# A change to a kernel

A Trainium2 kernel in raw Bass. Each change is traced through the code before it is run; then its result is given, and at the end why.

## The inputs

From the reference program:

~~~python
kernel_name = 'mk_seq_preln_d1_jaxref_r8_a25073'
_drawn_inputs = setup_inputs
def setup_inputs(seed: int=0):
    np.random.seed(seed)
    _w = jnp.asarray
    def _L0_attn_setup():
        import jax, jax.numpy as jnp
        import numpy as np
        N_HEADS = 16
        N_KV_HEADS = 4
        HEAD_DIM = 128
        D_MODEL = 256
        SINK = 4
        WINDOW = 32
        B, T = (2, 256)
        def _sink_window_mask(t: int) -> jnp.ndarray:
            pos = jnp.arange(t)
            q = pos[:, None]
            k = pos[None, :]
            return (k <= q) & ((k < SINK) | (k >= q - WINDOW + 1))
        def _masked_softmax(scores: jnp.ndarray, mask: jnp.ndarray) -> jnp.ndarray:
            floor = jnp.finfo(scores.dtype).min
            ms = jnp.where(mask, scores, floor)
            row_max = jnp.max(ms, axis=-1, keepdims=True)
            row_max = jnp.where(jnp.isfinite(row_max), row_max, jnp.zeros_like(row_max))
            ex = jnp.exp(ms - row_max) * mask.astype(scores.dtype)
            denom = jnp.maximum(jnp.sum(ex, axis=-1, keepdims=True), 1e-09)
            return ex / denom
        key = jax.random.key(seed)
        k0, k1, k2, k3, k4 = jax.random.split(key, 5)
        s = 1.0 / np.sqrt(D_MODEL)
        return {'x': jax.random.normal(k0, (B, T, D_MODEL), dtype=jnp.float32), 'wq': jax.random.normal(k1, (N_HEADS * HEAD_DIM, D_MODEL), dtype=jnp.float32) * s, 'wk': jax.random.normal(k2, (N_KV_HEADS * HEAD_DIM, D_MODEL), dtype=jnp.float32) * s, 'wv': jax.random.normal(k3, (N_KV_HEADS * HEAD_DIM, D_MODEL), dtype=jnp.float32) * s, 'wo': jax.random.normal(k4, (D_MODEL, N_HEADS * HEAD_DIM), dtype=jnp.float32) * s}
    _L0_attn_in = _L0_attn_setup()
    def _L0_ffn_setup():
        import jax, jax.numpy as jnp
        import numpy as np
        QMAX = 127.0
        QMIN = -128.0
        key = jax.random.key(seed)
        k1, k2, k3 = jax.random.split(key, 3)
        B, N, D, O = (4, 512, 256, 256)
        x = jax.random.normal(k1, (B, N, D), dtype=jnp.float32)
        weight = jax.random.normal(k2, (O, D), dtype=jnp.float32)
        bias = jax.random.normal(k3, (O,), dtype=jnp.float32)
        return {'x': x, 'weight': weight, 'bias': bias}
    _L0_ffn_in = _L0_ffn_setup()
    _d = {'L0_attn_x': _L0_attn_in['x'], 'L0_attn_wq': _L0_attn_in['wq'], 'L0_attn_wk': _L0_attn_in['wk'], 'L0_attn_wv': _L0_attn_in['wv'], 'L0_attn_wo': _L0_attn_in['wo'], 'L0_ffn_weight': _L0_ffn_in['weight'], 'L0_ffn_bias': _L0_ffn_in['bias']}
    _x0 = _d['L0_attn_x']
    _d['L0_attn_x'] = jax.random.normal(jax.random.fold_in(jax.random.key(seed), 1), (16, 256, 256), dtype=_x0.dtype)
    del _x0
    return _d
def setup_inputs(seed=0):
    import zlib
    import numpy as np
    out = dict(_drawn_inputs(seed))
    spreads = {}
    factors = {}
    for name, (base, spread) in spreads.items():
        noise = np.random.default_rng([zlib.crc32(name.encode()), seed]).standard_normal(out[name].shape)
        drawn = base * np.exp(spread * noise) if base else spread * noise
        out[name] = jnp.asarray(drawn.astype(out[name].dtype))
    for name, factor in factors.items():
        out[name] = (out[name] * factor).astype(out[name].dtype)
    return out
~~~

## The kernel

This version passes the check below. Parts that the changes do not touch are left out, as marked.

~~~python
from contextlib import ExitStack
import concourse.bass as bass
from concourse import mybir
F32 = mybir.dt.float32
F16 = mybir.dt.float16
BF16 = mybir.dt.bfloat16
I32 = mybir.dt.int32
ALU = mybir.AluOpType
ACT = mybir.ActivationFunctionType
AX = mybir.AxisListType
B, T, D = 16, 256, 256
H, KV, HD = 16, 4, 128
NT = 9
STEP, WIN, KEYS = 28, 32, 64
P_UP = 32768.0
MAGIC = 12582912.0
NU = B * KV
CHUNKS = [(0, 8), (8, 9)]
PAIRS = [(0, 0), (0, 1), (1, 0)]
BANK_Q = (0, 1)
BANK_S = (2, 3)
BANK_PT, BANK_KV = 2, 3
BANK_O = (4, 5)
BANK_F = 6
BANK_OUT = 7
KV_TILE = ((0, 0), (1, 0), (1, 1), (0, 1))
def q0_of(s):
    return 0 if s == 0 else STEP * s + 4
# ... lines 29 to 44 left out
WINDOW_COPIES = 2 * len(window_pieces()) + 2
def build(nc, x_d, wq_d, wk_d, wv_d, wo_d, wf_d, bias_d, mask_d, idh_d, idb_d, idf_d, out_d):
    with ExitStack() as ctx:
        def sb(name, shape, dt):
            return ctx.enter_context(nc.sbuf_tensor(name, shape, dt))
        def sem(name):
            return ctx.enter_context(nc.semaphore(name))
        X = sb("X", [128, 2 * B, D], F32)
        WqT = sb("WqT", [128, 2, 2, H * HD], F16)
        WkT = sb("WkT", [128, 2, 2, KV * HD], F16)
# ... lines 55 to 65 left out
        wo32 = pool16[:, :].bitcast(F32).rearrange("p (g n) -> p g n", g=KV)
# ... lines 67 to 94 left out
        VW = [VW0[:, :, :, :],
# ... lines 96 to 101 left out
        E = sb("E", [128, 2, NT, KEYS], F32)
        Pn = small[:, :, 0:NT * KEYS].rearrange("p u (s k) -> p u s k", k=KEYS)
        PP = sb("PP", [128, 2, NT, 2, KEYS], F16)
        PT = sb("PT", [128, 2, 1024], F16)
        OT = pool16[:, 0:4096].rearrange("p (u l h t) -> p u l h t", u=2, l=2, h=4)
# ... lines 107 to 116 left out
        ps = ctx.enter_context(nc.psum_tensor("ps", [128, 8, 512], F32))
        banks = [ps[:, i, :] for i in range(8)]
        def half(i, dt):
            return banks[i].bitcast(dt)
# ... lines 121 to 132 left out
        peak, w_h, ln_h = sem("peak"), sem("w_h"), sem("ln_h")
        k_h, v_h, q_h, expd = sem("k_h"), sem("v_h"), sem("q_h"), sem("expd")
        p_h, o_h = sem("p_h"), sem("o_h")
        cst_ok, ln_st, ln_xn, xt_ok = sem("cst_ok"), sem("ln_st"), sem("ln_xn"), sem("xt_ok")
        am_s = sem("am_s")
        w_s, w_l, w_mo, osc_ok, esc_ok = sem("w_s"), sem("w_l"), sem("w_mo"), sem("osc_ok"), sem("esc_ok")
        k_l, v_l, q_l = sem("k_l"), sem("v_l"), sem("q_l")
        s_m, s_mx, p_r = sem("s_m"), sem("s_mx"), sem("p_r")
# ... lines 141 to 143 left out
        f_t, f_y, f_z, wf_s, p_dve = sem("f_t"), sem("f_y"), sem("f_z"), sem("wf_s"), sem("p_dve")
        z_ok, ld_z = sem("z_ok"), sem("ld_z")
# ... lines 146 to 148 left out
        W_ORDER = ("k", "v", "q0", "q1", "q2", "q3", "o0", "o1", "o2", "o3")
        L_ORDER = ("k", "q0", "v", "q1", "q2", "q3", "o0", "o1", "o2", "o3")
        def w_at(name, j):
            return 2 * W_ORDER.index(name) + j + 1
        def l_at(name, j=1):
            return 2 * L_ORDER.index(name) + j + 1
        W_BANKS = {"k": (4, 5), "v": (6, 7), "q0": (0, 1), "q1": (4, 5), "q2": (4, 5), "q3": (4, 5),
                   "o0": (6, 1), "o1": (6, 1), "o2": (6, 1), "o3": (6, 1)}
        W_INTO = {"k": (WkT, 0, 4), "v": (WvT, 0, 5), "q0": (WqT, 0, 0), "q1": (WqT, 512, 1),
                  "q2": (WqT, 1024, 2), "q3": (WqT, 1536, 3)}
        def w_halves(name, j):
# ... lines 160 to 166 left out
        def w_bank(name, j):
            return banks[W_BANKS[name][j]][:, :].rearrange("p (k r) -> p k r", k=2)
        SETS = {"kv": (0, 4, 6, 2), "q0": (1, 0, 1, 3), "q": (2, 1, 4, 6), "o": (3, 6, 7, None)}
        def am_bank(name):
            return banks[BANK_OUT if name == "o" else BANK_S[0]]
# ... lines 172 to 179 left out
            dst = [bass.AP(Qs, ((p * 2 + l) * NT * 128) + 64 * f, [[4 * NT * 128, 128], [32, 2], [128, NT], [1, 32]])
                   for l in range(2)]
            return src, dst
        def k_views(b, f):
            src = bass.AP(ps, 512 * BANK_KV, [[4096, 128], [256, 2], [STEP, 8], [1, KEYS - 4]])
            snk = bass.AP(ps, 512 * BANK_KV, [[4096, 128], [256, 2], [0, 8], [1, 4]])
            return src, snk, [Kw[:, b % 2, 2 * f:2 * f + 2, l] for l in range(2)]
        def v_bank(b, t):
            return {(0, 0): 6, (0, 1): 7, (1, 1): 6}.get((b, t), BANK_KV)
        def o_view(j):
            return banks[BANK_O[j]][:, :].rearrange("p (h q) -> p h q", h=4), slice(128 * j, 128 * j + 128)
        def o_h_at(u, j):
            return 2 * (u - (u > NU - 3)) + j + 1
        def at(lag, t):
            return (t - lag) // KV if t >= lag and (t - lag) % KV == 0 and (t - lag) // KV < B else None
        block = ctx.enter_context(nc.Block())
# ... lines 196 to 249 left out
        def _(pe):
            def w_transpose(name, src, js=(0, 1)):
                for j in js:
                    for n in range(4):
                        if name[0] == "o":
                            piece = src[:, (n % 2) * 512 + (2 * j + n // 2) * 128:(n % 2) * 512 + (2 * j + n // 2) * 128 + 128]
                        else:
                            piece = src[:, (2 * j + n % 2) * D + (n // 2) * 128:(2 * j + n % 2) * D + (n // 2) * 128 + 128]
                        t = pe.transpose(banks[W_BANKS[name][j]][:, n * 128:n * 128 + 128], piece, idf[:, :])
                    t.then_inc(w_ps, 1)
# ... lines 260 to 268 left out
            def maxima_out(name):
                n, c0, c1, _ = SETS[name]
                m = c1 - c0
                pe.wait_ge(am_s, 2 * n + 2)
                pe.matmul(am_bank(name)[:, 128:128 + m], ones[0:m, :], dg[0:m, 0:m], start=True, stop=True).then_inc(am_ps, 1)
            def wo_transpose(g):
                pe.wait_ge(ld_o[g], 16)
                if g == 1:
                    pe.wait_ge(v_l, 4)
                elif g:
                    pe.wait_ge(w_l, l_at(f"o{g - 1}", 0))
                w_transpose(f"o{g}", wo32[:, g, :], (0,))
                pe.wait_ge(q_l, 2 * (g + 2) + 2)
                w_transpose(f"o{g}", wo32[:, g, :], (1,))
            def x_transpose(b):
                pe.wait_ge(ln_l, b + 1)
                if b == 1:
                    pe.wait_ge(v_l, 1)
                elif b == 2:
                    pe.wait_ge(w_l, l_at("o2", 0))
                elif b == 3:
                    pe.wait_ge(wf_s, 13)
                elif b > 3:
                    pe.wait_ge(f_y, 2 * (b - 3))
                i = BANK_KV if b == 0 else BANK_F
                v = half(i, F16).rearrange("p (k l t) -> p k l t", k=2, l=2)
                for k in range(2):
                    for l in range(2):
                        for t in range(2):
                            a = pe.transpose(v[:, k, l, t * 128:t * 128 + 128], xhl[:, t, l, k * 128:k * 128 + 128], idh[:, :])
                a.then_inc(xt_ps, 1)
            def k_fill(b, f):
                for j in range(2):
                    g = 2 * f + j
                    n = 0
                    for k in range(2):
                        for wl, xl in PAIRS:
                            n += 1
                            a = pe.matmul(banks[BANK_KV][:, j * 256:j * 256 + 256], WkT[:, k, wl, g * 128:g * 128 + 128],
                                          xT[:, b % 2, k, xl, :], start=(n == 1), stop=(n == 6))
                a.then_inc(k_ps, 1)
            def v_fill(b, t):
                n = 0
                for k in range(2):
                    for xl, wl in PAIRS:
                        n += 1
                        a = pe.matmul(banks[v_bank(b, t)][:, :], xT[:, b % 2, k, xl, t * 128:t * 128 + 128], WvT[:, k, wl, :],
                                      start=(n == 1), stop=(n == 6))
                a.then_inc(v_ps, 1)
            def q_fill(u, f):
                b, g = divmod(u, KV)
                if u:
                    pe.wait_ge(q_l, 2 * (u - 1) + f + 1)
                if b == 0:
                    pe.wait_ge(w_l, l_at(f"q{g}"))
                if f == 1 and 3 <= u <= 6:
                    pe.wait_ge(w_l, l_at(f"o{u - 3}"))
                if f == 0 and g == 0:
                    pe.wait_ge(xt_ok, b + 1)
                if f == 0 and u == 9:
                    pe.wait_ge(wf_s, 14)
                for j in range(2):
                    h = 4 * g + 2 * f + j
                    n = 0
                    for k in range(2):
                        for wl, xl in PAIRS:
                            n += 1
                            a = pe.matmul(banks[BANK_Q[f]][:, j * 256:j * 256 + 256], WqT[:, k, wl, h * 128:h * 128 + 128],
                                          xT[:, b % 2, k, xl, :], start=(n == 1), stop=(n == 6))
                a.then_inc(q_ps, 1)
            def scores(u):
                b, g = divmod(u, KV)
                p = u % 2
                pe.wait_ge(q_l, 2 * u + 2)
                if g in (0, 2):
                    pe.wait_ge(k_l, 2 * b + g // 2 + 1)
                for c, (s0, s1) in enumerate(CHUNKS):
                    if c == 0 and u == 0:
                        pe.wait_ge(w_s, S_Q)
                    elif c == 0 and u == NU - 1:
                        pe.wait_ge(s_m, u)
                    elif c == 0 and u > 1:
                        pe.wait_ge(pt_ok, u - 1)
                    if c == 1 and u == 0:
                        pe.wait_ge(k_l, 1)
                    if c == 1 and u > 0:
                        kv_free(u - 1)
                    for s in range(s0, s1):
                        w = max(s - 1, 0)
                        for n, (ql, kl) in enumerate(PAIRS):
                            a = pe.matmul(banks[BANK_S[c]][:, (s - s0) * KEYS:(s - s0 + 1) * KEYS],
                                          Qs[:, p, ql, s * 128:s * 128 + 128], Kw[:, b % 2, g, kl, w, :],
                                          start=(n == 0), stop=(n == 2))
                    a.then_inc(s_ps, 1)
            def kv_free(t):
                if t < 3:
                    pe.wait_ge((k_l, k_l, v_l)[t], (2, 3, 3)[t])
                elif t // KV + 1 < B:
                    kind, n = KV_TILE[t % KV]
                    pe.wait_ge(v_l if kind else k_l, 2 * (t // KV + 1) + n + 1)
                else:
                    pe.wait_ge(s_m, t + 1)
            def kv_fill(t):
                b, g = divmod(t, KV)
                pe.wait_ge(s_m, t + 1)
                if t == 0:
                    k_fill(0, 1)
                elif t == 1:
                    pe.wait_ge(xt_ok, 2)
                    k_fill(1, 0)
                elif t == 2:
                    v_fill(1, 0)
                    pe.wait_ge(w_l, l_at("o0", 0))
                    v_fill(1, 1)
                else:
                    if g == 0:
                        pe.wait_ge(xt_ok, b + 2)
                    kind, n = KV_TILE[g]
                    (v_fill if kind else k_fill)(b + 1, n)
            def p_transpose(u):
                p = u % 2
                pe.wait_ge(p_l, u + 1) if u < NU - 1 else pe.wait_ge(p_dve, 2)
                if u < NU - 2:
                    pe.wait_ge(s_m, u + 2 if u < NU - 3 else NU)
                else:
                    pe.wait_ge(pt_ok, u)
                v = half(BANK_PT, F16).rearrange("p (h q) -> p h q", h=4)
                for s in reversed(range(NT)):
                    a = pe.transpose(v[:, :, STEP * s:STEP * s + 32], PP[:, p, s].rearrange("p l k -> p (l k)"), idh[:, :])
                a.then_inc(pt_ps, 1)
            def pv(u, j):
                b, g = divmod(u, KV)
                if j == 0:
                    pe.wait_ge(pt_ok, u + 1)
                    if g == 0:
                        pe.wait_ge(vw[b % 2], 16 * WINDOW_COPIES * (b // 2 + 1))
                        if b == 0:
                            pe.wait_ge(z_ok, 1)
                        if b == 1:
                            pe.wait_ge(ld_z, 16)
                if u:
                    pe.wait_ge(o_l, 2 * u + j - 1)
                for s, c0, c1 in output_pieces(j):
                    w = max(s - 1, 0)
                    o = banks[BANK_O[j]][:, :].rearrange("p (h q) -> p h q", h=4)[:, :, c0 - 128 * j:c1 - 128 * j]
                    pt = PT[:, u % 2].rearrange("p (h q) -> p h q", h=4)[:, :, c0:c1]
                    pe.matmul(o, VW[b % 2][:, w, 0, g * 128:g * 128 + 128], pt, start=True, stop=False)
                    a = pe.matmul(o, VW[b % 2][:, w, 1, g * 128:g * 128 + 128], pt, start=False, stop=True)
                a.then_inc(o_ps, 1)
            def out_proj(u, h0=0, h1=4):
                b, g = divmod(u, KV)
                p = u % 2
                if h0 == 0:
                    pe.wait_ge(o_l, 2 * u + 2)
                    if b == 0:
                        pe.wait_ge(w_l, l_at(f"o{g}"))
                    if g == 0 and b:
                        pe.wait_ge(f_x2, b)
# ... lines 427 to 435 left out
                    a.then_inc(out_ps, 1)
            def ffn_t(b):
                pe.wait_ge(f_xq, b + 1)
                if b:
                    pe.wait_ge(f_y, 2 * b)
                v = half(BANK_F, BF16)[:, 0:512].rearrange("p (k t) -> p k t", k=2)
                for k in range(2):
                    for t in range(2):
                        a = pe.transpose(v[:, k, t * 128:t * 128 + 128], xq[:, t, k * 128:k * 128 + 128], idb[:, :])
                a.then_inc(ft_ps, 1)
            def ffn_mm(b):
                pe.wait_ge(f_t, b + 1)
                if b == 0:
                    pe.wait_ge(wf_s, 13)
                for t in range(2):
                    for k in range(2):
                        a = pe.matmul(banks[BANK_F][:, t * 256:t * 256 + 256], xqT[:, k, t * 128:t * 128 + 128],
                                      WfT[:, k, :], start=(k == 0), stop=(k == 1))
                a.then_inc(fm_ps, 1)
            def ffn_weights():
                v = half(BANK_F, BF16)[:, 0:512].rearrange("p (k o) -> p k o", k=2)
                pe.wait_ge(wf_s, 12)
                pe.wait_ge(ld_idb, 16)
                for k in range(2):
                    for t in range(2):
                        a = pe.transpose(v[:, k, t * 128:t * 128 + 128], wfi[:, t, k * 128:k * 128 + 128], idb[:, :])
                a.then_inc(wf_ps, 1)
                pe.wait_ge(q_l, 2 * 8 + 1)
                pe.matmul(banks[0][:, 0:256], ones[:, :], diag[:, :, :].rearrange("p t o -> p (t o)"),
                          start=True, stop=True).then_inc(wf_ps, 1)
            pe.wait_ge(ld_idf, 16)
# ... lines 467 to 486 left out
            w_transpose("q1", big[:, 1, :])
            pe.wait_ge(w_l, l_at("v"))
            v_fill(0, 0)
            v_fill(0, 1)
            for t in range(NU - 2):
                b, g = divmod(t, KV)
                back, more = t > 1, b + 1 < B
                last, mm = at(9, t), at(10, t)
                scores(t)
                if more and g == 0:
                    x_transpose(b + 1)
                if t == 1:
                    pe.wait_ge(v_l, 2)
                    columns_up("o")
                q_fill(t + 1, 0)
                if back:
                    pv(t - 2, 0)
                    pv(t - 2, 1)
                if mm is not None:
                    ffn_mm(mm)
                if t == 1:
                    maxima_out("o")
                q_fill(t + 1, 1)
                if t < 2:
                    pe.wait_ge(w_l, l_at(f"q{t + 1}"))
                    pe.wait_ge(ld_q[t + 2], 16)
                    w_transpose(f"q{t + 2}", big[:, t + 2, :])
                if t == 7:
                    ffn_weights()
                if more:
                    kv_fill(t)
                if last is not None:
                    ffn_t(last)
                if t > 0:
                    p_transpose(t - 1)
                if back:
                    if t == 2:
# ... lines 524 to 530 left out
            q_fill(u + 1, 1)
            pv(u - 2, 0)
            pv(u - 2, 1)
            ffn_mm(B - 3)
            scores(u + 1)
            p_transpose(u - 1)
            out_proj(u - 2)
            pv(u - 1, 0)
            pv(u - 1, 1)
            p_transpose(u)
            out_proj(u - 1, 0, 2)
# ... lines 542 to 554 left out
        def _(act):
            def weight_sum(n, dst, src, loaded):
                act.wait_ge(loaded, 16)
                if n:
                    act.wait_ge(peak, n)
                act.activation(mag[:, :], src, ACT.Abs, accum_out=dst).then_inc(peak, 1)
            def w_high(name):
                for j in range(2):
                    hi, _, c = w_halves(name, j)
                    act.wait_ge(w_ps, w_at(name, j))
                    act.wait_ge(w_s, {4: S_KV, 5: S_KV, 0: S_Q0, 6: S_O}.get(c, S_Q))
                    act.activation(hi, w_bank(name, j), ACT.Copy, scale=up[:, c:c + 1]).then_inc(w_h, 1)
            def ln_split(b):
                act.wait_ge(ln_xn, 2 * b + 2)
                if b:
                    act.wait_ge(xt_ps, b)
                act.activation(xhl[:, :, 0, :], xn[:, :, :], ACT.Copy).then_inc(ln_h, 1)
            def k_high(b, f):
                src, snk, dst = k_views(b, f)
                act.wait_ge(k_ps, 2 * b + f + 1)
                act.activation(dst[0][:, :, :, 4:KEYS], src, ACT.Copy)
                act.activation(dst[0][:, :, :, 0:4], snk, ACT.Copy).then_inc(k_h, 1)
            def v_high(b, t):
# ... lines 578 to 580 left out
                act.activation(Vn[:, t, 0, :], banks[v_bank(b, t)][:, :], ACT.Copy).then_inc(v_h, 1)
            def q_high(u, f):
                src, dst = q_views(u % 2, f)
                act.wait_ge(q_ps, 2 * u + f + 1)
                act.activation(dst[0], src, ACT.Copy).then_inc(q_h, 1)
            def exps(u):
                p = u % 2
                act.wait_ge(s_d, u + 1)
                if u == 0:
                    act.wait_ge(esc_ok, 1)
                act.activation(E[:, p], Sm[:, p], ACT.Exp, scale=esc[:, u % KV:u % KV + 1]).then_inc(expd, 1)
            def x_evac(b):
                act.wait_ge(xt_ps, b + 1)
                act.activation(xT[:, b % 2].rearrange("p k l t -> p (k l t)"),
                               half(BANK_KV if b == 0 else BANK_F, F16), ACT.Copy).then_inc(xt_ok, 1)
            def pt_evac(u):
                act.wait_ge(pt_ps, u + 1)
                act.activation(PT[:, u % 2], half(BANK_PT, F16), ACT.Copy).then_inc(pt_ok, 1)
            def ffn_t_evac(b):
                act.wait_ge(ft_ps, b + 1)
                if b:
                    act.wait_ge(fm_ps, b)
                act.activation(xqT[:, :, :], half(BANK_F, BF16)[:, 0:512].rearrange("p (k t) -> p k t", k=2),
                               ACT.Copy).then_inc(f_t, 1)
            def p_high(u):
                p = u % 2
                if u < NU - 1:
                    act.wait_ge(p_n, u + 1)
                else:
                    act.wait_ge(p_dve, 1)
                if u > 1:
                    act.wait_ge(pt_ps, u - 1)
                act.activation(PP[:, p, :, 0, :], Pn[:, p], ACT.Copy).then_inc(p_h, 1)
            def o_high(u, j):
                src, cols = o_view(j)
                act.wait_ge(o_ps, 2 * u + j + 1)
                if j == 0 and u > 1:
                    act.wait_ge(out_ps, u - 1)
                act.activation(OT[:, u % 2, 0, :, cols], src, ACT.Copy, scale=1.0 / P_UP).then_inc(o_h, 1)
# ... lines 620 to 638 left out
            for t in range(NU - 2):
                b, g = divmod(t, KV)
                before, back, more, last = t > 0, t > 1, b + 1 < B, at(9, t)
                if more and g == 0:
                    x_evac(b + 1)
                q_high(t + 1, 0)
                if back:
                    o_high(t - 2, 0)
                    o_high(t - 2, 1)
                if before:
                    p_high(t - 1)
                exps(t)
                q_high(t + 1, 1)
                if t == 0:
                    w_high("q2")
                if t == 1:
                    w_high("q3")
                if t == 2 or (g == 1 and t > 1 and b + 2 < B):
                    ln_split(b + 2)
                if t == 0:
                    k_high(0, 1)
                elif t == 1:
# ... lines 661 to 664 left out
                elif more:
                    kind, n = KV_TILE[g]
                    (v_high if kind else k_high)(b + 1, n)
                if last is not None:
                    ffn_t_evac(last)
                if before:
                    pt_evac(t - 1)
                if t == 0:
                    for n in range(1, KV):
                        weight_sum(6 + n, amo[:, n:n + 1], wo32[:, n, :], ld_o[n])
                if 1 <= t <= 4:
# ... lines 676 to 696 left out
        def _(dve):
            def ln_stats(b):
                p = b % 2
                dve.wait_ge(ld_x[b], 16)
                for t in range(2):
                    dve.bn_stats(st[:, p, t, :], X[:, 2 * b + t, :]).then_inc(ln_st, 1)
                    dve.wait_ge(ln_st, 4 * b + 2 * t + 1)
                    dve.bn_aggr(mv[:, p, t, :], st[:, p, t, :]).then_inc(ln_st, 1)
# ... lines 705 to 712 left out
            def k_low(b, f):
                src, snk, dst = k_views(b, f)
                dve.wait_ge(k_h, 2 * b + f + 1)
                dve.tensor_tensor(dst[1][:, :, :, 4:KEYS], src, dst[0][:, :, :, 4:KEYS], ALU.subtract)
                dve.tensor_tensor(dst[1][:, :, :, 0:4], snk, dst[0][:, :, :, 0:4], ALU.subtract).then_inc(k_l, 1)
            def v_low(b, t):
                dve.wait_ge(v_h, 2 * b + t + 1)
                dve.tensor_tensor(Vn[:, t, 1, :], banks[v_bank(b, t)][:, :], Vn[:, t, 0, :], ALU.subtract).then_inc(v_l, 1)
            def q_low(u, f):
                src, dst = q_views(u % 2, f)
                dve.wait_ge(q_h, 2 * u + f + 1)
                dve.tensor_tensor(dst[1], src, dst[0], ALU.subtract).then_inc(q_l, 1)
# ... lines 725 to 733 left out
            def probs(u):
                p = u % 2
                dve.wait_ge(expd, u + 1)
                dve.tensor_reduce(sm[:, p, :], E[:, p], AX.X, ALU.add).then_inc(p_r, 1)
                dve.wait_ge(p_r, 3 * u + 1)
                dve.tensor_scalar(sg[:, p, :], sm[:, p, :], 1e-9, 1.0 / P_UP, ALU.max, ALU.mult).then_inc(p_r, 1)
                dve.wait_ge(p_r, 3 * u + 2)
                dve.reciprocal(rr[:, p, :], sg[:, p, :]).then_inc(p_r, 1)
            def o_high(u, j):
                src, cols = o_view(j)
                dve.wait_ge(o_ps, 2 * u + j + 1)
                if j == 0:
                    dve.wait_ge(out_ps, u - 1)
                dve.tensor_scalar(OT[:, u % 2, 0, :, cols], src, 1.0 / P_UP, None, ALU.mult).then_inc(o_h2, 1)
            def o_low(u, j):
                src, cols = o_view(j)
                if u == NU - 3:
                    dve.wait_ge(o_h2, j + 1)
                else:
                    dve.wait_ge(o_h, o_h_at(u, j))
                dve.scalar_tensor_tensor(OT[:, u % 2, 1, :, cols], src, 1.0 / P_UP, OT[:, u % 2, 0, :, cols],
                                         ALU.mult, ALU.subtract).then_inc(o_l, 1)
            def ffn_residual(b):
                x2 = X[:, 2 * b:2 * b + 2, :]
                dve.wait_ge(out_ps, KV * b + 4)
                if b == 0:
                    dve.wait_ge(osc_ok, 1)
                dve.scalar_tensor_tensor(x2, banks[BANK_OUT][:, :].rearrange("p (t d) -> p t d", t=2), osc[:, 0:1],
                                         x2, ALU.mult, ALU.add).then_inc(f_x2, 1)
            def ffn_stats(b):
                dve.wait_ge(f_x2, b + 1)
                for t in range(2):
                    dve.bn_stats(st2[:, t, :], X[:, 2 * b + t, :]).then_inc(f_st, 1)
                    dve.wait_ge(f_st, 4 * b + 2 * t + 1)
                    dve.bn_aggr(mv2[:, t, :], st2[:, t, :]).then_inc(f_st, 1)
# ... lines 769 to 787 left out
            def ffn_out(b):
                dve.wait_ge(fm_ps, b + 1)
                if b:
                    dve.wait_ge(f_o, 2 * b - 1)
                for t in range(2):
                    dve.scalar_tensor_tensor(y[:, t, :], banks[BANK_F][:, t * 256:t * 256 + 256], fx[:, 2 + t:3 + t],
                                             wsrow[:, :], ALU.mult, ALU.mult).then_inc(f_y, 1)
                    if b == B - 1:
                        dve.wait_ge(f_y, 2 * b + t + 1)
                        dve.wait_ge(f_xb, 1)
                        dve.tensor_tensor(yo[:, b % 2, t, :], yo[:, b % 2, t, :], y[:, t, :], ALU.add).then_inc(f_z, 1)
            def maxima(name):
                n, c0, c1, _ = SETS[name]
                m = c1 - c0
                dve.wait_ge(am_ps, 2 * n + 1)
                dve.tensor_reduce(top[0:m, :], am_bank(name)[0:m, 0:128], AX.X, ALU.max).then_inc(am_s, 1)
                dve.wait_ge(am_s, 2 * n + 1)
                dve.tensor_scalar(dg[0:m, 0:m], idf[0:m, 0:m], top[0:m, 0:1], None, ALU.mult).then_inc(am_s, 1)
# ... lines 806 to 817 left out
            def w_low(name):
                for j in range(2):
                    hi, lo, c = w_halves(name, j)
                    dve.wait_ge(w_h, w_at(name, j))
                    dve.scalar_tensor_tensor(lo, w_bank(name, j), up[:, c:c + 1], hi, ALU.mult, ALU.subtract).then_inc(w_l, 1)
# ... lines 823 to 847 left out
            def ffn_weights():
                dve.wait_ge(wf_ps, 1)
                dve.tensor_copy(WfT[:, :, :], half(BANK_F, BF16)[:, 0:512].rearrange("p (k o) -> p k o", k=2)).then_inc(wf_s, 1)
                dve.wait_ge(wf_ps, 2)
                dve.tensor_copy(wsrow[:, :], banks[0][:, 0:256]).then_inc(wf_s, 1)
# ... lines 853 to 876 left out
            for t in range(NU - 2):
# ... lines 878 to 885 left out
                    dve.wait_ge(peak, 10)
                    dve.tensor_reduce(am[:, 6:7], amo[:, :], AX.X, ALU.max).then_inc(w_mo, 1)
                    maxima("o")
                q_low(t + 1, 0)
                if t == 1:
                    scales("o")
                    dve.wait_ge(w_s, S_O)
                    dve.tensor_tensor(osc[:, :], dn[:, 5:6], dn[:, 6:7], ALU.mult).then_inc(osc_ok, 1)
                if done is not None:
                    ffn_residual(done)
                if back:
                    o_low(t - 2, 0)
                    o_low(t - 2, 1)
                probs(t)
                q_low(t + 1, 1)
                if t == 0:
                    w_low("q2")
                if t == 1:
                    w_low("q3")
                if done is not None:
                    ffn_stats(done)
                if norm is not None:
                    ffn_norm(norm)
# ... lines 909 to 911 left out
                    ln_stats(b + 2)
                if t == 2 or (g == 1 and t > 1 and b + 2 < B):
                    ln_norm(b + 2)
                if mm is not None:
                    ffn_out(mm)
                if t == 5:
                    ffn_weight_scale()
                if t == 6:
                    ffn_weight_round()
                if t == 7:
                    ffn_weights()
                if t == 0:
                    k_low(0, 1)
                elif t == 1:
                    k_low(1, 0)
                elif t == 2:
                    v_low(1, 0)
                    v_low(1, 1)
                elif more:
                    kind, n = KV_TILE[g]
                    (v_low if kind else k_low)(b + 1, n)
                if 1 <= t <= 4:
                    w_low(f"o{t - 1}")
            u = NU - 2
# ... lines 936 to 939 left out
                o_low(u - 2, j)
            probs(u)
            q_low(u + 1, 1)
            ffn_out(B - 3)
            ffn_stats(B - 2)
            s_max(u + 1)
            for j in range(2):
                o_high(u - 1, j)
                o_low(u - 1, j)
            probs(u + 1)
            p = (u + 1) % 2
            dve.wait_ge(p_r, 3 * NU)
            dve.wait_ge(p_l, NU - 2)
            dve.tensor_tensor(Pn[:, p], E[:, p], rr[:, p, :].unsqueeze(2).to_broadcast([128, NT, KEYS]),
                              ALU.mult).then_inc(p_dve, 1)
            dve.wait_ge(p_h, NU)
            dve.tensor_tensor(PP[:, p, :, 1, :], Pn[:, p], PP[:, p, :, 0, :], ALU.subtract).then_inc(p_dve, 1)
            ffn_norm(B - 2)
# ... lines 958 to 969 left out
        def _(pool):
            def ln_rstd(b):
                p = b % 2
                pool.wait_ge(ln_st, 4 * b + 4)
                pool.tensor_tensor(rs[:, p, :, 1], mv[:, p, :, 1], cst[:, 0:2], ALU.add).then_inc(ln_rs, 1)
                pool.wait_ge(ln_rs, 2 * b + 1)
                pool.tensor_tensor(rs[:, p, :, 0], rs[:, p, :, 1], cst[:, 2:4], ALU.pow).then_inc(ln_rs, 1)
            def ln_low(b):
                pool.wait_ge(ln_h, b + 1)
                pool.tensor_tensor(xhl[:, :, 1, :], xn[:, :, :], xhl[:, :, 0, :], ALU.subtract).then_inc(ln_l, 1)
            def f_rstd(b):
                pool.wait_ge(f_st, 4 * b + 4)
                pool.tensor_tensor(rs2[:, :, 1], mv2[:, :, 1], cst[:, 0:2], ALU.add).then_inc(f_rs, 1)
                pool.wait_ge(f_rs, 2 * b + 1)
                pool.tensor_tensor(rs2[:, :, 0], rs2[:, :, 1], cst[:, 2:4], ALU.pow).then_inc(f_rs, 1)
            def s_shift(u):
                p = u % 2
                pool.wait_ge(s_mx, u + 1)
                pool.tensor_tensor(Sm[:, p], Sm[:, p], mx[:, p, :].unsqueeze(2).to_broadcast([128, NT, KEYS]),
                                   ALU.subtract).then_inc(s_d, 1)
            def p_norm(u):
                p = u % 2
                pool.wait_ge(p_r, 3 * u + 3)
                if u > 1:
                    pool.wait_ge(p_l, u - 1)
                pool.tensor_tensor(Pn[:, p], E[:, p], rr[:, p, :].unsqueeze(2).to_broadcast([128, NT, KEYS]),
                                   ALU.mult).then_inc(p_n, 1)
            def p_low(u):
                p = u % 2
                pool.wait_ge(p_h, u + 1)
                pool.tensor_tensor(PP[:, p, :, 1, :], Pn[:, p], PP[:, p, :, 0, :], ALU.subtract).then_inc(p_l, 1)
# ... lines 1001 to 1005 left out
            def ffn_store(b):
                pool.wait_ge(f_y, 2 * b + 2)
                add_bias(b, y[:, :, :]).then_inc(f_o, 1)
                pool.wait_ge(f_o, 2 * b + 1)
                pool.tensor_tensor(yo[:, b % 2], yo[:, b % 2], X[:, 2 * b:2 * b + 2, :], ALU.add).then_inc(f_o, 1)
# ... lines 1011 to 1015 left out
            for t in range(NU - 2):
                b, g = divmod(t, KV)
                done, kept = at(6, t), at(11, t)
                if t:
                    p_norm(t - 1)
                s_shift(t)
                if t:
                    p_low(t - 1)
                if kept is not None:
                    ffn_store(kept)
                if t == 3 or (g == 2 and t > 2 and b + 2 < B):
                    ln_low(b + 2)
                if done is not None:
                    f_rstd(done)
                if g == 0 and b + 2 < B:
                    ln_rstd(b + 2)
            p_norm(NU - 3)
            s_shift(NU - 2)
            p_low(NU - 3)
            ffn_store(B - 3)
            f_rstd(B - 2)
            s_shift(NU - 1)
# ... lines 1038 to 1054 left out
_INS = ["L0_attn_x", "L0_attn_wq", "L0_attn_wk", "L0_attn_wv", "L0_attn_wo", "L0_ffn_weight", "L0_ffn_bias"]
def kernel(**inputs):
# ... lines 1057 to 1066 left out
    for name, a, dt in given:
        arrays[f"in_{name}"] = a
        args.append(nc.dram_tensor(f"in_{name}", a.shape, dt, kind="ExternalInput").ap())
    args.append(nc.dram_tensor("out_0", (B, T, D), F32, kind="ExternalOutput").ap())
# ... lines 1071 to 1074 left out
~~~

## The check

Each version is built for the chip and then run in the instruction-level simulator with its race detector on. The run must end, and the outputs must be finite and agree with the reference within bounds. A version can fail by a data race, a semaphore race, a deadlock, NaN or inf, wrong values, a read of memory that it has not written, or a refusal by the build. The simulator fills memory that was never written with NaN and refuses most reads of bytes that still belong to an earlier tile.

## Change 1, to the kernel above

~~~diff
--- before.py
+++ after.py
@@ -19,9 +19,10 @@
 PAIRS = [(0, 0), (0, 1), (1, 0)]
 BANK_Q = (0, 1)
 BANK_S = (2, 3)
-BANK_PT, BANK_KV = 2, 3
+BANK_PT = 2
+BANK_F = 3
 BANK_O = (4, 5)
-BANK_F = 6
+BANK_KV = 6
 BANK_OUT = 7
 KV_TILE = ((0, 0), (1, 0), (1, 1), (0, 1))
 def q0_of(s):
@@ -153,7 +154,7 @@
         def l_at(name, j=1):
             return 2 * L_ORDER.index(name) + j + 1
         W_BANKS = {"k": (4, 5), "v": (6, 7), "q0": (0, 1), "q1": (4, 5), "q2": (4, 5), "q3": (4, 5),
-                   "o0": (6, 1), "o1": (6, 1), "o2": (6, 1), "o3": (6, 1)}
+                   "o0": (0, 1), "o1": (0, 1), "o2": (0, 1), "o3": (0, 1)}
         W_INTO = {"k": (WkT, 0, 4), "v": (WvT, 0, 5), "q0": (WqT, 0, 0), "q1": (WqT, 512, 1),
                   "q2": (WqT, 1024, 2), "q3": (WqT, 1536, 3)}
         def w_halves(name, j):
@@ -180,12 +181,14 @@
             dst = [bass.AP(Qs, ((p * 2 + l) * NT * 128) + 64 * f, [[4 * NT * 128, 128], [32, 2], [128, NT], [1, 32]])
                    for l in range(2)]
             return src, dst
+        def k_bank(b, f):
+            return BANK_F if (b, f) == (0, 0) else BANK_KV
         def k_views(b, f):
-            src = bass.AP(ps, 512 * BANK_KV, [[4096, 128], [256, 2], [STEP, 8], [1, KEYS - 4]])
-            snk = bass.AP(ps, 512 * BANK_KV, [[4096, 128], [256, 2], [0, 8], [1, 4]])
+            src = bass.AP(ps, 512 * k_bank(b, f), [[4096, 128], [256, 2], [STEP, 8], [1, KEYS - 4]])
+            snk = bass.AP(ps, 512 * k_bank(b, f), [[4096, 128], [256, 2], [0, 8], [1, 4]])
             return src, snk, [Kw[:, b % 2, 2 * f:2 * f + 2, l] for l in range(2)]
         def v_bank(b, t):
-            return {(0, 0): 6, (0, 1): 7, (1, 1): 6}.get((b, t), BANK_KV)
+            return {(0, 1): BANK_OUT, (1, 1): BANK_F}.get((b, t), BANK_KV)
         def o_view(j):
             return banks[BANK_O[j]][:, :].rearrange("p (h q) -> p h q", h=4), slice(128 * j, 128 * j + 128)
         def o_h_at(u, j):
@@ -273,25 +276,13 @@
                 pe.matmul(am_bank(name)[:, 128:128 + m], ones[0:m, :], dg[0:m, 0:m], start=True, stop=True).then_inc(am_ps, 1)
             def wo_transpose(g):
                 pe.wait_ge(ld_o[g], 16)
-                if g == 1:
-                    pe.wait_ge(v_l, 4)
-                elif g:
-                    pe.wait_ge(w_l, l_at(f"o{g - 1}", 0))
-                w_transpose(f"o{g}", wo32[:, g, :], (0,))
                 pe.wait_ge(q_l, 2 * (g + 2) + 2)
-                w_transpose(f"o{g}", wo32[:, g, :], (1,))
+                w_transpose(f"o{g}", wo32[:, g, :])
             def x_transpose(b):
                 pe.wait_ge(ln_l, b + 1)
-                if b == 1:
-                    pe.wait_ge(v_l, 1)
-                elif b == 2:
-                    pe.wait_ge(w_l, l_at("o2", 0))
-                elif b == 3:
-                    pe.wait_ge(wf_s, 13)
-                elif b > 3:
-                    pe.wait_ge(f_y, 2 * (b - 3))
-                i = BANK_KV if b == 0 else BANK_F
-                v = half(i, F16).rearrange("p (k l t) -> p k l t", k=2, l=2)
+                if b:
+                    pe.wait_ge(s_m, 1 if b == 1 else 4 * (b - 1))
+                v = half(BANK_F, F16).rearrange("p (k l t) -> p k l t", k=2, l=2)
                 for k in range(2):
                     for l in range(2):
                         for t in range(2):
@@ -304,7 +295,7 @@
                     for k in range(2):
                         for wl, xl in PAIRS:
                             n += 1
-                            a = pe.matmul(banks[BANK_KV][:, j * 256:j * 256 + 256], WkT[:, k, wl, g * 128:g * 128 + 128],
+                            a = pe.matmul(banks[k_bank(b, f)][:, j * 256:j * 256 + 256], WkT[:, k, wl, g * 128:g * 128 + 128],
                                           xT[:, b % 2, k, xl, :], start=(n == 1), stop=(n == 6))
                 a.then_inc(k_ps, 1)
             def v_fill(b, t):
@@ -321,11 +312,11 @@
                     pe.wait_ge(q_l, 2 * (u - 1) + f + 1)
                 if b == 0:
                     pe.wait_ge(w_l, l_at(f"q{g}"))
-                if f == 1 and 3 <= u <= 6:
+                if f == 0 and 3 <= u <= 6:
                     pe.wait_ge(w_l, l_at(f"o{u - 3}"))
                 if f == 0 and g == 0:
                     pe.wait_ge(xt_ok, b + 1)
-                if f == 0 and u == 9:
+                if f == 0 and u == 10:
                     pe.wait_ge(wf_s, 14)
                 for j in range(2):
                     h = 4 * g + 2 * f + j
@@ -345,14 +336,14 @@
                 for c, (s0, s1) in enumerate(CHUNKS):
                     if c == 0 and u == 0:
                         pe.wait_ge(w_s, S_Q)
-                    elif c == 0 and u == NU - 1:
+                    elif u == NU - 1:
                         pe.wait_ge(s_m, u)
                     elif c == 0 and u > 1:
                         pe.wait_ge(pt_ok, u - 1)
                     if c == 1 and u == 0:
                         pe.wait_ge(k_l, 1)
                     if c == 1 and u > 0:
-                        kv_free(u - 1)
+                        f_free(u - 1)
                     for s in range(s0, s1):
                         w = max(s - 1, 0)
                         for n, (ql, kl) in enumerate(PAIRS):
@@ -360,29 +351,38 @@
                                           Qs[:, p, ql, s * 128:s * 128 + 128], Kw[:, b % 2, g, kl, w, :],
                                           start=(n == 0), stop=(n == 2))
                     a.then_inc(s_ps, 1)
-            def kv_free(t):
-                if t < 3:
-                    pe.wait_ge((k_l, k_l, v_l)[t], (2, 3, 3)[t])
-                elif t // KV + 1 < B:
-                    kind, n = KV_TILE[t % KV]
-                    pe.wait_ge(v_l if kind else k_l, 2 * (t // KV + 1) + n + 1)
-                else:
-                    pe.wait_ge(s_m, t + 1)
+            def f_free(t):
+                b, g = divmod(t, KV)
+                if t == 0:
+                    pe.wait_ge(xt_ok, 2)
+                elif t == 2:
+                    pe.wait_ge(v_l, 4)
+                elif t == 8:
+                    pe.wait_ge(wf_s, 13)
+                elif g == 3 and b + 2 < B:
+                    pe.wait_ge(xt_ok, b + 3)
+                elif at(9, t) is not None:
+                    pe.wait_ge(f_t, at(9, t) + 1)
+                elif at(10, t) is not None and t < NU - 2:
+                    pe.wait_ge(f_y, 2 * at(10, t) + 2)
             def kv_fill(t):
                 b, g = divmod(t, KV)
-                pe.wait_ge(s_m, t + 1)
                 if t == 0:
+                    pe.wait_ge(v_l, 1)
                     k_fill(0, 1)
                 elif t == 1:
                     pe.wait_ge(xt_ok, 2)
+                    pe.wait_ge(k_l, 2)
                     k_fill(1, 0)
                 elif t == 2:
+                    pe.wait_ge(k_l, 3)
                     v_fill(1, 0)
-                    pe.wait_ge(w_l, l_at("o0", 0))
+                    pe.wait_ge(s_m, t + 1)
                     v_fill(1, 1)
                 else:
                     if g == 0:
                         pe.wait_ge(xt_ok, b + 2)
+                    pe.wait_ge(k_l if g < 2 else v_l, 2 * b + (2, 3, 3, 4)[g])
                     kind, n = KV_TILE[g]
                     (v_fill if kind else k_fill)(b + 1, n)
             def p_transpose(u):
@@ -408,6 +408,8 @@
                             pe.wait_ge(ld_z, 16)
                 if u:
                     pe.wait_ge(o_l, 2 * u + j - 1)
+                elif j == 0:
+                    pe.wait_ge(w_l, l_at("q3"))
                 for s, c0, c1 in output_pieces(j):
                     w = max(s - 1, 0)
                     o = banks[BANK_O[j]][:, :].rearrange("p (h q) -> p h q", h=4)[:, :, c0 - 128 * j:c1 - 128 * j]
@@ -436,8 +438,10 @@
                     a.then_inc(out_ps, 1)
             def ffn_t(b):
                 pe.wait_ge(f_xq, b + 1)
-                if b:
+                if b == B - 1:
                     pe.wait_ge(f_y, 2 * b)
+                else:
+                    pe.wait_ge(s_m, min(4 * b + 10, NU))
                 v = half(BANK_F, BF16)[:, 0:512].rearrange("p (k t) -> p k t", k=2)
                 for k in range(2):
                     for t in range(2):
@@ -446,7 +450,9 @@
             def ffn_mm(b):
                 pe.wait_ge(f_t, b + 1)
                 if b == 0:
-                    pe.wait_ge(wf_s, 13)
+                    pe.wait_ge(wf_s, 14)
+                if b < B - 2:
+                    pe.wait_ge(s_m, min(4 * b + 11, NU))
                 for t in range(2):
                     for k in range(2):
                         a = pe.matmul(banks[BANK_F][:, t * 256:t * 256 + 256], xqT[:, k, t * 128:t * 128 + 128],
@@ -456,11 +462,12 @@
                 v = half(BANK_F, BF16)[:, 0:512].rearrange("p (k o) -> p k o", k=2)
                 pe.wait_ge(wf_s, 12)
                 pe.wait_ge(ld_idb, 16)
+                pe.wait_ge(s_m, 9)
                 for k in range(2):
                     for t in range(2):
                         a = pe.transpose(v[:, k, t * 128:t * 128 + 128], wfi[:, t, k * 128:k * 128 + 128], idb[:, :])
                 a.then_inc(wf_ps, 1)
-                pe.wait_ge(q_l, 2 * 8 + 1)
+                pe.wait_ge(q_l, 2 * 9 + 1)
                 pe.matmul(banks[0][:, 0:256], ones[:, :], diag[:, :, :].rearrange("p t o -> p (t o)"),
                           start=True, stop=True).then_inc(wf_ps, 1)
             pe.wait_ge(ld_idf, 16)
@@ -493,17 +500,13 @@
                 back, more = t > 1, b + 1 < B
                 last, mm = at(9, t), at(10, t)
                 scores(t)
-                if more and g == 0:
-                    x_transpose(b + 1)
+                if back:
+                    pv(t - 2, 0)
+                    pv(t - 2, 1)
                 if t == 1:
                     pe.wait_ge(v_l, 2)
                     columns_up("o")
                 q_fill(t + 1, 0)
-                if back:
-                    pv(t - 2, 0)
-                    pv(t - 2, 1)
-                if mm is not None:
-                    ffn_mm(mm)
                 if t == 1:
                     maxima_out("o")
                 q_fill(t + 1, 1)
@@ -511,12 +514,18 @@
                     pe.wait_ge(w_l, l_at(f"q{t + 1}"))
                     pe.wait_ge(ld_q[t + 2], 16)
                     w_transpose(f"q{t + 2}", big[:, t + 2, :])
-                if t == 7:
-                    ffn_weights()
                 if more:
                     kv_fill(t)
+                if t == 0:
+                    x_transpose(1)
+                elif g == 3 and b + 2 < B:
+                    x_transpose(b + 2)
+                if t == 8:
+                    ffn_weights()
                 if last is not None:
                     ffn_t(last)
+                if mm is not None:
+                    ffn_mm(mm)
                 if t > 0:
                     p_transpose(t - 1)
                 if back:
@@ -531,10 +540,10 @@
             q_fill(u + 1, 1)
             pv(u - 2, 0)
             pv(u - 2, 1)
-            ffn_mm(B - 3)
             scores(u + 1)
             p_transpose(u - 1)
             out_proj(u - 2)
+            ffn_mm(B - 3)
             pv(u - 1, 0)
             pv(u - 1, 1)
             p_transpose(u)
@@ -592,7 +601,7 @@
             def x_evac(b):
                 act.wait_ge(xt_ps, b + 1)
                 act.activation(xT[:, b % 2].rearrange("p k l t -> p (k l t)"),
-                               half(BANK_KV if b == 0 else BANK_F, F16), ACT.Copy).then_inc(xt_ok, 1)
+                               half(BANK_F, F16), ACT.Copy).then_inc(xt_ok, 1)
             def pt_evac(u):
                 act.wait_ge(pt_ps, u + 1)
                 act.activation(PT[:, u % 2], half(BANK_PT, F16), ACT.Copy).then_inc(pt_ok, 1)
@@ -639,22 +648,18 @@
             for t in range(NU - 2):
                 b, g = divmod(t, KV)
                 before, back, more, last = t > 0, t > 1, b + 1 < B, at(9, t)
-                if more and g == 0:
-                    x_evac(b + 1)
-                q_high(t + 1, 0)
+                if before:
+                    p_high(t - 1)
                 if back:
                     o_high(t - 2, 0)
                     o_high(t - 2, 1)
-                if before:
-                    p_high(t - 1)
+                q_high(t + 1, 0)
                 exps(t)
                 q_high(t + 1, 1)
                 if t == 0:
                     w_high("q2")
                 if t == 1:
                     w_high("q3")
-                if t == 2 or (g == 1 and t > 1 and b + 2 < B):
-                    ln_split(b + 2)
                 if t == 0:
                     k_high(0, 1)
                 elif t == 1:
@@ -665,10 +670,16 @@
                 elif more:
                     kind, n = KV_TILE[g]
                     (v_high if kind else k_high)(b + 1, n)
+                if t == 0:
+                    x_evac(1)
+                elif g == 3 and b + 2 < B:
+                    x_evac(b + 2)
                 if last is not None:
                     ffn_t_evac(last)
                 if before:
                     pt_evac(t - 1)
+                if t == 2 or (g == 1 and t > 1 and b + 2 < B):
+                    ln_split(b + 2)
                 if t == 0:
                     for n in range(1, KV):
                         weight_sum(6 + n, amo[:, n:n + 1], wo32[:, n, :], ld_o[n])
@@ -886,22 +897,36 @@
                     dve.wait_ge(peak, 10)
                     dve.tensor_reduce(am[:, 6:7], amo[:, :], AX.X, ALU.max).then_inc(w_mo, 1)
                     maxima("o")
+                if done is not None:
+                    ffn_residual(done)
+                if back:
+                    o_low(t - 2, 0)
+                    o_low(t - 2, 1)
                 q_low(t + 1, 0)
                 if t == 1:
                     scales("o")
                     dve.wait_ge(w_s, S_O)
                     dve.tensor_tensor(osc[:, :], dn[:, 5:6], dn[:, 6:7], ALU.mult).then_inc(osc_ok, 1)
-                if done is not None:
-                    ffn_residual(done)
-                if back:
-                    o_low(t - 2, 0)
-                    o_low(t - 2, 1)
                 probs(t)
                 q_low(t + 1, 1)
                 if t == 0:
                     w_low("q2")
                 if t == 1:
                     w_low("q3")
+                if t == 0:
+                    k_low(0, 1)
+                elif t == 1:
+                    k_low(1, 0)
+                elif t == 2:
+                    v_low(1, 0)
+                    v_low(1, 1)
+                elif more:
+                    kind, n = KV_TILE[g]
+                    (v_low if kind else k_low)(b + 1, n)
+                if mm is not None:
+                    ffn_out(mm)
+                if t == 8:
+                    ffn_weights()
                 if done is not None:
                     ffn_stats(done)
                 if norm is not None:
@@ -912,24 +937,10 @@
                     ln_stats(b + 2)
                 if t == 2 or (g == 1 and t > 1 and b + 2 < B):
                     ln_norm(b + 2)
-                if mm is not None:
-                    ffn_out(mm)
                 if t == 5:
                     ffn_weight_scale()
                 if t == 6:
                     ffn_weight_round()
-                if t == 7:
-                    ffn_weights()
-                if t == 0:
-                    k_low(0, 1)
-                elif t == 1:
-                    k_low(1, 0)
-                elif t == 2:
-                    v_low(1, 0)
-                    v_low(1, 1)
-                elif more:
-                    kind, n = KV_TILE[g]
-                    (v_low if kind else k_low)(b + 1, n)
                 if 1 <= t <= 4:
                     w_low(f"o{t - 1}")
             u = NU - 2
@@ -940,12 +951,12 @@
                 o_low(u - 2, j)
             probs(u)
             q_low(u + 1, 1)
-            ffn_out(B - 3)
             ffn_stats(B - 2)
             s_max(u + 1)
             for j in range(2):
                 o_high(u - 1, j)
                 o_low(u - 1, j)
+            ffn_out(B - 3)
             probs(u + 1)
             p = (u + 1) % 2
             dve.wait_ge(p_r, 3 * NU)
@@ -1017,21 +1028,19 @@
                 b, g = divmod(t, KV)
                 done, kept = at(6, t), at(11, t)
                 if t:
-                    p_norm(t - 1)
+                    p_low(t - 1)
                 s_shift(t)
-                if t:
-                    p_low(t - 1)
                 if kept is not None:
                     ffn_store(kept)
                 if t == 3 or (g == 2 and t > 2 and b + 2 < B):
                     ln_low(b + 2)
+                p_norm(t)
                 if done is not None:
                     f_rstd(done)
                 if g == 0 and b + 2 < B:
                     ln_rstd(b + 2)
-            p_norm(NU - 3)
+            p_low(NU - 3)
             s_shift(NU - 2)
-            p_low(NU - 3)
             ffn_store(B - 3)
             f_rstd(B - 2)
             s_shift(NU - 1)
~~~

### Trace

1. The diff in order:
- Constants: `BANK_F` 6→3, `BANK_KV` 3→6.
- `W_BANKS`: o0..o3 move to banks (0, 1).
- `k_bank`: new, bank 3 for (0,0), else 6. `v_bank`: (0,1)→7, (1,1)→3, else 6.
- `wo_transpose`: both halves behind one `q_l` wait.
- `x_transpose`: always bank 3, waits `s_m`.
- `q_fill`: the `w_l` wait moves to f=0, the `wf_s` wait to u=10.
- `scores`: `f_free` replaces `kv_free`; at u=63 both chunks wait `s_m`.
- `kv_fill`: waits become `v_l`/`k_l`.
- `pv(0,0)`: waits for q3.
- `ffn_t`, `ffn_mm`, `ffn_weights`: bank 3, new `s_m` waits.
- Loops: PE, ACT, DVE and Pool are reordered, and the tails of PE, DVE and Pool too.

2. Bank 6, waits listed. Does each fill find its predecessor read? v(0,0) is `v_l` 1. t=0: `pe.wait_ge(v_l, 1)`, k(0,1) gives `k_l` 2. t=1: waits 2, k(1,0) gives 3. t=2: waits 3, v(1,0) gives `v_l` 3. t=3: g=3 waits `v_l` 4, k(1,1) gives `k_l` 4. t=4: `2 * b + 2`=4. t=5: `k_l` 5, v(2,0) gives 5. t=6: `v_l` 5, v(2,1). t=7: `v_l` 6, k(2,1). t=8: `k_l` 6. The pattern repeats to t=59. Each low part follows its high part through `k_h` or `v_h`, so ACT is finished as well.

3. Bank 3, first trips. `scores(0)` chunk 1 waits `k_l` 1, the release of k(0,0). `x_transpose(1)` at t=0 waits `s_m` 1; `f_free(0)` waits `xt_ok` 2. At t=1 nothing else uses bank 3. Does `scores(2)` overwrite unread `scores(1)`? `p_transpose(0)`, earlier on PE, waits `s_m` 2. At t=2 v(1,1) waits `s_m` 3 and `f_free(2)` waits `v_l` 4. At t=3 `x_transpose(2)` waits `s_m` 4*(2-1)=4, and `f_free(3)` waits `xt_ok` 3.

4. Bank 3, middle trips. t=8: `ffn_weights` waits `s_m` 9, `f_free(8)` waits `wf_s` 13. t=9: `ffn_t(0)` waits `s_m` 10, then `f_t` 1. t=10: `ffn_mm(0)` waits `s_m` 11, then `f_y` 2. t=11: `x_transpose(4)` waits 12, then `xt_ok` 5. The residues 3, 1 and 2 never compete inside the `elif` chain, and t=8 has residue 0. At most one auxiliary use falls in each trip.

5. Bank 3, the tail. t=61: `ffn_t(13)` waits min(62,64)=62; `f_free(61)` waits `f_t` 14. `scores(63)` waits `s_m` 63. `ffn_mm(13)` now follows `scores(63)`, yet its wait is 4*13+11=63, which does not cover the read of `scores(63)`. Is that a race? Between them stands `p_transpose(61)`: 61 < 62 and not 61 < 61, so it waits `s_m` NU=64. PE has passed 64 before `ffn_mm(13)`.

6. `ffn_t(14)` takes the `else` and waits only `s_m` 64, not `f_y` 28. Can it overwrite `ffn_mm(13)` before `ffn_out(13)` reads it? It also waits `f_xq` 15. The DVE tail has `ffn_out(B - 3)` ahead of `ffn_norm(B - 2)`; the Trainium skill (TensorE page) calls the VectorE queue strict FIFO, and its DRAIN section says a next op does not start until the pipe empties. The semaphore comes from a later op in `ffn_quant`, whose body is left out, so the read is finished by then provided DVE produces it. `ffn_t(15)` waits `f_y` 30.

7. Banks 0 and 1. `wo_transpose(0)` waits `q_l` 6, both halves of q unit 2 read. `q_fill(3,0)` waits `w_l` for o0 at j=1, so both banks are free; u=6 waits for o3. The FFN sum at t=8 waits `q_l` 19, the release of `q_fill(9,0)`; `q_fill(10,0)` at t=9 waits `wf_s` 14. The call site of `wo_transpose` is left out; its wait on `q_l` 2*(g+2)+2 makes t=g+1 the natural place.

8. Banks 4 and 5. `pv(0,0)` at t=2 now precedes `q_fill(3,0)`, losing that wait on q3. The new `pe.wait_ge(w_l, l_at("q3"))` closes it, and j=1 runs after it.

9. SBUF reuse. `x_evac(b+2)` at t=4b+3 overwrites `xT[b%2]`. The last q fill of batch b was at t=4b+2 and `kv_fill(t)` reads batch b+1; `xt_ps` follows both on PE. OT shares storage with `wo32`: `o_high(0)` waits `o_ps`, after `wo_transpose(0)` on PE at t=1, and `o_high(1)` after `wo_transpose(1)` at t=2. Hidden aliases cannot be judged.

10. Pool: `p_norm(t)` moves into trip t. It waits `p_r` 3t+3 and `p_l` t-1, so Pn's earlier reader is done. `exps(t)` overwrites E read by `p_norm(t-2)`: `s_shift(t)` follows `p_low(t-1)`, which needs `p_h` t, which needs `p_n` t. Closed by semaphores. `rr` is covered by the same chain through `expd`.

11. Deadlock in the loop? ACT `p_high(t-1)` needs Pool's p_norm of trip t-1, which needs `probs(t-1)`. `s_shift(t)` then needs `s_max(t)` and `p_high(t-1)`, both reachable. PE `pv(t-2)` needs `pt_evac(t-2)` from ACT's previous trip. `x_transpose(2)` at t=3 needs `ln_low(2)`, which stands in Pool's t=3 before `p_norm(3)`, with `ln_split(2)` at ACT t=2. DVE `ffn_out(0)` at t=10 comes after the kv low part; PE issues `kv_fill` then `ffn_mm`, the same order. `ffn_weights` agrees at t=8. At t=0 `peak` 10 follows `x_evac(1)`, needing `s_m` 1 and other work of trip 0 and the prologue. No cycle is seen.

12. Deadlock in the tail? Pool has `p_low(61)` before `s_shift(62)`, so ACT must issue `p_high(61)` before `exps(62)`. `ffn_store(13)` precedes `s_shift(63)` and needs `ffn_out(13)`, now behind `o_high(61)`, hence behind `pv(61)` and `pt_evac(61)`. ACT must therefore issue `pt_evac(61)` before `exps(63)`. That ACT tail is left out and unchanged; the loop pattern (`p_high(t-1)`, `exps(t)`, `pt_evac(t-1)`) satisfies both. The visible part: `scores(63)`, `p_transpose(61)` (`s_m` 64, `p_l` 62), `ffn_mm(13)`, `pv(61)` against DVE `s_max(63)`, `o_high(61)`, `ffn_out(13)` progresses.

13. FFN values. `ffn_out(13)` reads `fx` before `ffn_norm(14)`; in the loop `ffn_out(b)` stays in trip 4b+10, before `ffn_norm(b+1)` at 4b+11. `y` reuse waits `f_o` 2b-1. `wsrow` is written at t=8, read at t=10, and `ffn_mm(0)` waits `wf_s` 14. Nothing stale appears.

14. Weighing. No printed line gives a fault. The riskiest new access is `ffn_mm(13)` into bank 3 after `scores(63)`, closed by `p_transpose(61)` waiting for `NU`. The remaining risk is the unseen ACT tail order, where a mismatch would hang. The forecast is a pass.

Verdict before the run: it passes the check (chance of passing: 80 in 100).

### Result

The version passed the check. It also gave the right result on a Trainium2 chip.

## Why change 1 passed

A near version failed with a data race:

~~~text
PsumBankConflict: PSUM bank conflict (core 0): PE WRITE(ps) and the earlier DVE READ(ps) both use PSUM bank 4, partitions 0-31, and nothing orders them: the earlier instruction is DVE instruction #80 and engine PE is only synchronized with DVE instructions through #79.
[cut]
~~~

From that version to this one:

~~~diff
--- before.py
+++ after.py
@@ -409,4 +409,6 @@
                 if u:
                     pe.wait_ge(o_l, 2 * u + j - 1)
+                elif j == 0:
+                    pe.wait_ge(w_l, l_at("q3"))
                 for s, c0, c1 in output_pieces(j):
                     w = max(s - 1, 0)
~~~

The version holds although `pv(0, 0)` lost an ordering it used to inherit. The q3 weight transposes use banks 4 and 5 (`"q3": (4, 5)`), and `w_low("q3")` on DVE reads both at t=1. `pv(0, 0)` and `pv(0, 1)` write the same banks at t=2, since `BANK_O = (4, 5)`.

Before the change, `q_fill(3, 0)` came ahead of both `pv` calls in trip 2, and its `pe.wait_ge(w_l, l_at(f"q{g}"))` with g=3 waited for `w_l` 12. The change puts both `pv` calls ahead of that fill. `pt_ok` 1 cannot replace the wait: `pt_evac(0)` follows `w_high("q3")` on ACT, but says nothing about DVE's `w_low`. For u=0 the `if u:` wait is skipped.

The added `pe.wait_ge(w_l, l_at("q3"))` waits for 2*5+1+1 = 12, the increment of the second half, so it covers bank 5 as well as bank 4.

Without it, the near version failed: PE writes `ps` in bank 4 while DVE #80 reads it, with PE synchronized only through #79. The message does not name the source lines; the pair is likely `pv(0, 0)` against `w_low("q3")` with j=0. The message states the checker's rule, that nothing orders the two uses of one bank. The Trainium skill's PSUM page says such an overlap raises `PSUM_COLLISION` on the chip.

The trace in hindsight. Step 8 decided it: it names the lost wait on q3 and the added line that replaces it, and notes that `pv(0, 1)` runs after that wait. The near run confirms that line is needed.

Step 6 is false in "a next op does not start until the pipe empties": the same VectorE page says a next op that is not held starts earlier. The printed semaphores close that place. `ffn_store(13)` waits `f_y` 28, then Pool issues `s_shift(63)`, `exps(63)` follows through `s_d` 64, and `probs(63)` waits `expd` 64 before `ffn_norm(B - 2)`.

Step 6 also rested on the unprinted `ffn_quant`, step 7 on the unseen call of `wo_transpose`, step 9 on unseen aliases, step 12 on the ACT tail. The simulator pass settles step 12's doubt about a hang there.

To carry over. When a reordering moves a PSUM write ahead of an instruction whose wait also protected that bank, list the bank's earlier users, weight-preparation reads included, and check that the moved write now waits for the last of them, especially on the first trip where the usual wait is skipped.
